# A change to a kernel

A Trainium2 kernel in raw Bass. Each change is traced through the code before it is run; then its result is given, and at the end why.

## The inputs

From the reference program:

~~~python
kernel_name = 'mk_cond_resid_d4_seqx_r8_6bd789'
~~~

The reference program's inputs, by name, type and shape:

~~~text
x: float32 [8, 128, 512]
itok_B_3_7: int32 [8]
pos_BxS: int32 [8, 128]
itok_B_0_7: int32 [8]
itok_B_0_23: int32 [8]
mask_BxS_bf1: bool [8, 128]
L0_cond_weight: float32 [8, 512, 512]
L1_cond_wq: float32 [512, 4096]
L1_cond_wk: float32 [512, 1024]
L1_cond_wv: float32 [512, 1024]
L1_cond_wo: float32 [4096, 512]
L1_cond_aq: float32 [8, 512, 16]
L1_cond_bq: float32 [8, 16, 4096]
L1_cond_ak: float32 [8, 512, 16]
L1_cond_bk: float32 [8, 16, 1024]
L1_cond_av: float32 [8, 512, 16]
L1_cond_bv: float32 [8, 16, 1024]
L1_cond_ao: float32 [8, 4096, 16]
L1_cond_bo: float32 [8, 16, 512]
L2_cond_A: float32 [8, 512, 16]
L2_cond_B: float32 [8, 16, 512]
L3_cond_W: float32 [512, 512]
L3_cond_b: float32 [512]
L3_cond_lora_As: float32 [32, 512, 16]
L3_cond_lora_Bs: float32 [32, 16, 512]
~~~

## The kernel

This version passes the check below. Parts that the changes do not touch are left out, as marked.

~~~python
from contextlib import ExitStack
import numpy as np
import concourse.bass as bass
from concourse import mybir
P = 128
F32 = mybir.dt.float32
F32R = mybir.dt.float32r
F16 = mybir.dt.float16
I32 = mybir.dt.int32
U8 = mybir.dt.uint8
ALU = mybir.AluOpType
ACT = mybir.ActivationFunctionType
# ... lines 13 to 21 left out
R_PACK = 16
P_SCALE = 4096.0
LORA_SCALE = 2.0
def program(nc, x, lora_ids, pos, attn_ids, slot_ids, mask, w0, wq, wk, wv, wo, aq, bq, ak, bk, av, bv, ao, bo,
            l2a, l2b, w3, b3, l3a, l3b, ident_c, causal_c, rope_c, gather_c, twin_c, out):
    B, T, HID = x.shape
    KC = HID // P
    D = P
    KVH = wk.shape[1] // D
    G = wq.shape[1] // wk.shape[1]
    R = aq.shape[2]
    NT = B * T
    assert R == R_PACK and KC * R * 2 == P
    HALF = B // 2
    HT = HALF * T
    PAIRS = B // 2
    GW = G * D
# ... lines 39 to 49 left out
    with whole:
        def sb(ctx, name, shape, dt=F32):
            return ctx.enter_context(nc.sbuf_tensor(name, shape, dt))
        def ps(ctx, name, shape, dt=F32):
            return ctx.enter_context(nc.psum_tensor(name, shape, dt))
        def sem(ctx, name):
            return ctx.enter_context(nc.semaphore(name))
        def project(pe, bank, w_hi, w_lo, b_pack, ax, cols, half):
# ... lines 58 to 62 left out
            for pair in range(PAIRS // 2):
                n = half * PAIRS // 2 + pair
                last = pe.matmul(bank[:, pair * 2 * T:(pair + 1) * 2 * T], b_pack[:, n, cols],
                                 ax[:, n * 2 * T:(n + 1) * 2 * T], start=False, stop=(pair == PAIRS // 2 - 1))
            return last
        res = sb(whole, "res", [P, B, HID])
# ... lines 69 to 73 left out
        raw_w = sb(whole, "raw_w", [P, KC, GW])
        raw_b = sb(whole, "raw_b", [P, PAIRS, GW])
        row_gather = sb(whole, "row_gather", [2 * R, 2, P])
        twin = sb(whole, "twin", [P, 3])
        l2b_sel = sb(whole, "l2b_sel", [P, HID])
        l2a_sel = sb(whole, "l2a_sel", [P, KC, B, R])
        l3a_sel = sb(whole, "l3a_sel", [P, KC, B, R])
        last_gathered = sem(whole, "last_gathered")
        w3_in = sem(whole, "w3_in")
        bo_in = sem(whole, "bo_in")
        l2_in = sem(whole, "l2_in")
        l3a_in = sem(whole, "l3a_in")
# ... lines 86 to 95 left out
        blk_hi = [sb(attn, "blk_hi0", [P, KC, GW], F32R)]
        blk_lo = [sb(attn, "blk_lo0", [P, KC, GW], F32R)]
        blk_b = [sb(attn, "blk_b0", [P, PAIRS, GW], F32R)]
# ... lines 99 to 101 left out
        UNITS = B
# ... lines 103 to 106 left out
        def load_block_w(dma, n):
            kind, cols = block_source(n)
            dma.dma_start(raw_w[:, :, :], (wk, wv, wq)[kind][:, cols].rearrange("(c p) n -> p c n", p=P)).then_inc(raw_w_in, 16)
        def load_block_b(dma, n):
            kind, cols = block_source(n)
            src = (bq_sel if kind == 2 else bkv_sel[:, :, kind, :])[:, :, cols]
            load_rows(dma, raw_b, src, raw_b_in)
        def load_rows(dma, pack, src, done):
            for quad in range(4):
                dma.dma_start(pack[32 * quad:32 * quad + 32, :, :], src.rearrange("(c two) r n -> (two r) c n", two=2)).then_inc(done, 16)
        with ExitStack() as c:
# ... lines 118 to 146 left out
            raw_hi_done = sem(c, "raw_hi_done")
            raw_lo_done = sem(c, "raw_lo_done")
# ... lines 149 to 167 left out
            with nc.Block() as block:
                @block.sync
                def _(sp):
                    sp.dma_start(id_rows[:, 0, :], lora_ids.rearrange("(a b) -> a b", a=1)).then_inc(lora_ids_in, 16)
                    sp.dma_start(res[:, 0, :], x[0]).then_inc(x_in[0], 16)
                    sp.wait_ge(lora_ids_in, 16)
                    for b in range(B):
# ... lines 175 to 178 left out
                        if b == 0:
                            for k in range(KC):
                                cols = slice(k * P, (k + 1) * P)
# ... lines 182 to 185 left out
                        if b + 1 < B:
                            sp.dma_start(res[:, b + 1, :], x[b + 1]).then_inc(x_in[b + 1], 16)
# ... lines 188 to 190 left out
                                         src[bass.DynSlice(pick, 1)].rearrange("a (c p) r -> p (a c) r", p=P)).then_inc(a_in[b], 16)
                        if b == 4:
                            sp.wait_ge(gathered_kv, 2 * B * 16)
                            load_block_w(sp, 0)
# ... lines 195 to 202 stand in the diff
                    pool.dma_start(mask_u8[:, :], mask.rearrange("b t -> (b t)").partition_broadcast(P)).then_inc(tables_in, 16)
                    pool.dma_start(causal[:, :], causal_c).then_inc(tables_in, 16)
                    pool.dma_start(rope_cols[:, :], rope_c).then_inc(tables_in, 16)
# ... lines 206 to 219 left out
                def _(pe):
                    def transposes(b):
# ... lines 222 to 224 left out
                        for j in range(TILES):
# ... lines 226 to 232 left out
                            for n in range(KC):
                                src = res[:, b, n * P:(n + 1) * P] if j == 0 else w0_raw[b % 2][:, n, (j - 1) * P:j * P]
                                mm = pe.matmul(ps_ring[m % 3][:, n * P:(n + 1) * P], src, ident[:, :], start=True, stop=True)
                            mm.then_inc(tile_ready, 1)
                    def product(b):
# ... lines 238 to 241 left out
                        for k in range(KC):
# ... lines 243 to 246 left out
                            mm = pe.matmul(ps_y[i][:, :], xt_lo[i][:, row], wt_hi[i][:, k, :], start=False, stop=(k == KC - 1))
                        mm.then_inc(y_ready, 1)
                    def turn_x1(b):
# ... lines 250 to 252 left out
                        for k in range(KC):
                            mm = pe.matmul(ps_x1[:, k, :], res[:, b, k * P:(k + 1) * P], ident[:, :], start=True, stop=True)
                        mm.then_inc(x1t_ready, 1)
                    def adapters(b):
# ... lines 257 to 262 left out
                        for k in range(KC):
                            pe.matmul(ps_a[:, :, :], x1t_hi[:, k, cols], a_hi[i][:, k, :, :], start=(k == 0), stop=False)
                            pe.matmul(ps_a[:, :, :], x1t_hi[:, k, cols], a_lo[i][:, k, :, :], start=False, stop=False)
                            mm = pe.matmul(ps_a[:, :, :], x1t_lo[:, k, cols], a_hi[i][:, k, :, :], start=False, stop=(k == KC - 1))
                        mm.then_inc(ax_ready, 1)
                    def turn_ax(b):
# ... lines 269 to 273 left out
                        for n in range(3):
                            mm = pe.matmul(ps_at[:, n, :], axn[b % 2][:, n, :, :, :].rearrange("p a b r -> p (a b r)"),
                                           ident_r[:, :], start=True, stop=True)
                        mm.then_inc(axt_ready, 1)
# ... lines 278 to 290 left out
                def _(act):
                    def split(b):
# ... lines 293 to 295 left out
                        for j in range(TILES):
                            m = TILES * b + j
                            act.wait_ge(tile_ready, m + 1)
                            act.activation(xt_hi[i][:, :] if j == 0 else wt_hi[i][:, j - 1, :], ps_ring[m % 3][:, :],
                                           ACT.Copy).then_inc(tile_hi_done, 1)
# ... lines 301 to 303 left out
                    def split_a(b):
# ... lines 305 to 307 left out
                        act.activation(a_hi[b % 2][:, :, :, :], a_raw[:, b, :, :, :], ACT.Copy).then_inc(a_hi_done, 1)
                    def copy_axt(b):
                        act.wait_ge(axt_ready, b + 1)
                        cols = slice(b * T, (b + 1) * T)
                        for n, dst in enumerate((axt[0], axt[1], axt_v)):
                            act.activation(dst[:, cols], ps_at[:, n, :], ACT.Copy).then_inc(axt_done, 1)
# ... lines 314 to 317 left out
                    act.activation(ident_r[:, :], ident[:, :], ACT.Copy).then_inc(ident_ready, 1)
                    act.activation(ident_h[:, :], ident[:, :], ACT.Copy).then_inc(ident_ready, 1)
                    split(0)
                    for b in range(B + 3):
# ... lines 322 to 336 left out
                        if b in (5, 6):
                            for k in range(2 * (b - 5), 2 * (b - 5) + 2):
                                act.activation(blk_hi[0][:, k, :], raw_w[:, k, :], ACT.Copy).then_inc(raw_hi_done, 1)
                        if b == B:
                            act.wait_ge(raw_b_in, 64)
                            for p in range(PAIRS):
                                act.activation(blk_b[0][:, p, :], raw_b[:, p, :], ACT.Copy).then_inc(raw_hi_done, 1)
                @block.vector
                def _(dve):
                    def split(b):
                        i = b % 2
                        for j in range(TILES):
                            m = TILES * b + j
                            hi, lo = (xt_hi[i][:, :], xt_lo[i][:, :]) if j == 0 else (wt_hi[i][:, j - 1, :], wt_lo[i][:, j - 1, :])
                            dve.wait_ge(tile_hi_done, m + 1)
                            dve.tensor_tensor(lo, ps_ring[m % 3][:, :], hi.bitcast(F32), ALU.subtract).then_inc(tile_lo_done, 1)
                    def add(b):
                        dve.wait_ge(y_ready, b + 1)
                        dve.tensor_tensor(res[:, b, :], ps_y[b % 2][:, :], res[:, b, :], ALU.add).then_inc(x1_done, 1)
                    def split_x1(b):
                        dve.wait_ge(x1t_hi_done, b + 1)
                        cols = slice(b * T, (b + 1) * T)
                        dve.tensor_tensor(x1t_lo[:, :, cols], ps_x1[:, :, :], x1t_hi[:, :, cols].bitcast(F32),
                                          ALU.subtract).then_inc(x1t_lo_done, 1)
                    def split_a(b):
                        dve.wait_ge(a_hi_done, b + 1)
                        dve.tensor_tensor(a_lo[b % 2][:, :, :, :], a_raw[:, b, :, :, :], a_hi[b % 2][:, :, :, :].bitcast(F32),
                                          ALU.subtract).then_inc(a_lo_done, 1)
                    def pack_ax(b):
# ... lines 366 to 370 left out
                        for quad in (0, 2):
                            dve.tensor_copy(axn[i][:, :, quad, i, :], ps_a[:, :, :]).then_inc(axn_done, 1)
                        dve.wait_ge(axn_done, 4 * b + 2)
                        for quad in (1, 3):
                            dve.tensor_tensor(axn[i][:, :, quad, i, :], ps_a[:, :, :],
                                              axn[i][:, :, 0, i, :].bitcast(F32), ALU.subtract).then_inc(axn_done, 1)
# ... lines 377 to 381 left out
                    def angles(quarter, part):
                        if part == 0:
# ... lines 384 to 387 left out
                            step(dve.tensor_scalar(ang[:, :], pos_i[:, :], rope_cols[:, 0:1], None, ALU.mult))
                            step(dve.tensor_scalar(turns[:, :], ang[:, :], 1.0 / TWO_PI, quarter, ALU.mult, ALU.add))
                            step(dve.tensor_scalar(turns[:, :], turns[:, :], MAGIC, -MAGIC, ALU.add, ALU.add))
                        elif part == 1:
                            for share in (PI_A, PI_B):
                                step(dve.scalar_tensor_tensor(ang[:, :], turns[:, :], -share, ang[:, :], ALU.mult, ALU.add))
                        else:
                            step(dve.scalar_tensor_tensor(ang[:, :], turns[:, :], -PI_C, ang[:, :], ALU.mult, ALU.add))
                            if quarter:
                                step(dve.tensor_scalar(ang[:, :], ang[:, :], TWO_PI / 4, None, ALU.add))
                            step(dve.tensor_scalar(ang[:, :], ang[:, :], PI_LIMIT, -PI_LIMIT, ALU.min, ALU.max))
                    def mask_table():
                        mb = maskbias[:, :, :].rearrange("p b t -> p (b t)")
# ... lines 401 to 416 stand in the diff
                        elif b < 6:
                            angles(0.25, b - 3)
                        elif b == 6:
                            mask_table()
                        elif b == 7:
                            block_lo(0, 2)
# ... lines 423 to 425 left out
                    for b in range(B + 3):
                        if b + 1 < B:
                            split(b + 1)
                        if b < B:
                            tables(b)
                            add(b)
                        if 1 <= b <= B:
                            split_x1(b - 1)
                            split_a(b - 1)
                        if 2 <= b <= B + 1:
# ... lines 436 to 443 stand in the diff
        ao_raw = sb(late, "ao_raw", [P, B, G, R])
        kt = sb(late, "kt", [P, NT])
        v_hi3 = sb(late, "v_hi3", [P, B, D], F32R)
# ... lines 447 to 454 left out
        def load_wq(dma, g):
            dma.dma_start(raw_w[:, :, :], wq[:, bass.DynSlice(g * GW, GW)].rearrange("(c p) n -> p c n", p=P)).then_inc(wq_in, 16)
        def load_bq(dma, g, h):
            for quad in range(4):
                dma.dma_start(raw_b[32 * quad:32 * quad + 32, 2 * h:2 * h + 2, :],
                              bq_sel.rearrange("(c two) r n -> (two r) c n", two=2)[:, 2 * h:2 * h + 2, bass.DynSlice(g * GW, GW)]
# ... lines 461 to 465 left out
        def load_kv(dma, g, h):
            one = bass.DynSlice(g, 1)
            cols, half = slice(h * HT, (h + 1) * HT), slice(h * HALF, (h + 1) * HALF)
# ... lines 469 to 471 left out
        with ExitStack() as c:
            blk_hi.append(sb(c, "blk_hi1", [P, KC, GW], F32R))
            blk_lo.append(sb(c, "blk_lo1", [P, KC, GW], F32R))
            blk_b.append(sb(c, "blk_b1", [P, PAIRS, GW], F32R))
# ... lines 476 to 478 left out
            k_sin = [sb(c, f"k_sin{i}", [P, HT]) for i in range(2)]
            kr = [sb(c, f"kr{i}", [P, HT]) for i in range(2)]
            ps_p = [ps(c, f"ps_p{i}", [P, GW]) for i in range(4)]
# ... lines 482 to 487 stand in the diff
            v_out = [sem(c, f"v_out{i}") for i in range(2)]
            k_mult = sem(c, "k_mult")
            k_done = sem(c, "k_done")
            k_out = [sem(c, f"k_out{i}") for i in range(2)]
            BLOCKS = 2 * VB
            VU = VB * UNITS
# ... lines 494 to 499 stand in the diff
                        if n < VU:
                            h, b = divmod(n, UNITS)
                            sp.wait_ge(v_lo_done, n + 1)
                            g = slice(h * GW // D, (h + 1) * GW // D)
# ... lines 504 to 510 left out
                        blk, u = divmod(n, UNITS)
                        if u == KC - 1:
                            sp.wait_ge(raw_lo_done, UNITS * blk + KC)
                            if blk + 2 <= BLOCKS:
                                load_block_w(sp, blk + 2)
                            else:
                                load_wq(sp, 1)
                        if u == UNITS - 1:
                            sp.wait_ge(raw_lo_done, UNITS * (blk + 1))
# ... lines 520 to 534 left out
                def _(act):
                    for n in range(BLOCKS * UNITS):
                        blk, u = divmod(n, UNITS)
                        i = (blk + 1) % 2
                        if u == 0:
                            act.wait_ge(raw_w_in, 16 * (blk + 2))
                            if blk >= 1:
                                act.wait_ge(p_ready, UNITS * blk)
                        if u == KC:
                            act.wait_ge(raw_b_in, 64 * (blk + 2))
                        if u < KC:
                            act.activation(blk_hi[i][:, u, :], raw_w[:, u, :], ACT.Copy).then_inc(raw_hi_done, 1)
                        else:
                            act.activation(blk_b[i][:, u - KC, :], raw_b[:, u - KC, :], ACT.Copy).then_inc(raw_hi_done, 1)
                        if n < VU:
                            act.wait_ge(p_ready, n + 1)
                            if n >= 2:
                                act.wait_ge(v_out[n % 2], 32 * (n // 2))
                            act.activation(v_hi[n % 2][:, :], ps_p[n % 4][:, :], ACT.Copy).then_inc(v_hi_done, 1)
# ... lines 554 to 559 stand in the diff
                            i = (blk + 1) % 2
                            dve.wait_ge(raw_hi_done, n + 1)
                            if u < KC:
                                dve.tensor_tensor(blk_lo[i][:, u, :], raw_w[:, u, :], blk_hi[i][:, u, :].bitcast(F32),
                                                  ALU.subtract).then_inc(raw_lo_done, 1)
                            else:
                                p = u - KC
                                dve.tensor_tensor(blk_b[i][low, p, :], raw_b[low, p, :], blk_b[i][low, p, :].bitcast(F32),
                                                  ALU.subtract).then_inc(raw_lo_done, 1)
                        if n == 2:
                            dve.tensor_scalar(cos_t[:, :], cos_t[:, :], rope_cols[:, 1:2], None, ALU.mult).then_inc(scaled, 1)
                            dve.tensor_scalar(sin_t[:, :], sin_t[:, :], rope_cols[:, 2:3], None, ALU.mult).then_inc(scaled, 1)
                        if n == VU:
                            dve.wait_ge(scaled, 2)
                        if n < VU:
                            dve.wait_ge(v_hi_done, n + 1)
                            dve.tensor_tensor(v_lo[n % 2][:, :], ps_p[n % 4][:, :], v_hi[n % 2][:, :].bitcast(F32),
                                              ALU.subtract).then_inc(v_lo_done, 1)
                        else:
# ... lines 579 to 584 left out
                            dve.tensor_tensor(k_cos[i][:, :], ps_p[n % 4][:, :], cos_t[:, tok], ALU.mult).then_inc(k_mult, 1)
                            for to, at in ((0, 64), (64, 0)):
                                dve.tensor_tensor(k_sin[i][to:to + 64, :], ps_p[n % 4][at:at + 64, :], sin_t[to:to + 64, tok],
                                                  ALU.mult).then_inc(k_mult, 1)
                @block.gpsimd
                def _(pool):
# ... lines 591 to 595 left out
                    for m in range(VU + G):
# ... lines 597 to 601 left out
                        pool.tensor_tensor(rotated, k_cos[i][:, :], k_sin[i][:, :], ALU.add).then_inc(k_done, 1)
                @block.tensor
                def _(pe):
                    for n in range(BLOCKS * UNITS + G):
                        blk, u = divmod(n, UNITS)
                        i = blk % 2
                        if u == 0 and blk >= 1:
                            pe.wait_ge(raw_lo_done, UNITS * blk)
# ... lines 610 to 613 left out
                        if n < VU:
                            tok = slice(u * T, (u + 1) * T)
                            o = ps_p[n % 4][:, :]
                            for k in range(KC):
# ... lines 618 to 623 stand in the diff
                            project(pe, ps_p[n % 4], blk_hi[i], blk_lo[i], blk_b[i], axt[0], head, 0).then_inc(p_ready, 1)
                        else:
                            head = slice(u // 2 * D, (u // 2 + 1) * D)
                            project(pe, ps_p[n % 4], blk_hi[i], blk_lo[i], blk_b[i], axt[1], head, n % 2).then_inc(p_ready, 1)
        with ExitStack() as c:
            wq_raw, bq_raw, wq_hi, wq_lo, bq_pack = raw_w, raw_b, blk_hi[0], blk_lo[0], blk_b[0]
            wo_hi = sb(c, "wo_hi", [P, G, HID], F32R)
            wo_lo = sb(c, "wo_lo", [P, G, HID], F32R)
            ao_pack = sb(c, "ao_pack", [P, B, G, 2, R], F32R)
# ... lines 633 to 688 left out
            with nc.Block() as block:
# ... lines 690 to 828 left out
                def _(dve):
# ... lines 830 to 840 left out
                    def bq_lo_part(n, p):
                        dve.wait_ge(bq_hi_done, n)
                        lo = slice(P // 2, P)
# ... lines 844 to 858 left out
                    def add(t, b):
                        dve.wait_ge(out_ready, t + 1)
                        dve.tensor_tensor(res[:, b, :], ps_out[:, :], res[:, b, :], ALU.add).then_inc(res_done, 1)
                        dve.tensor_tensor(axo[:, b, :], ps_ao[0:2 * R, 0:T], axo[:, b, :], ALU.add).then_inc(axo_done, 1)
# ... lines 863 to 911 left out
                def _(pe):
                    def queries(n, half, h, weights=None):
# ... lines 914 to 918 left out
                        project(pe, ps_q[h % 2], wq_hi, wq_lo, bq_pack, axt[0], slice(h * D, (h + 1) * D), half).then_inc(q_ready, 1)
                    def scores(t, g, b):
# ... lines 921 to 926 left out
                        at = (b % HALF) * T
                        for h in range(G):
                            mm = pe.matmul(ps_s[b % 2][:, h, :], qt[:, half, h, at:at + T], kt[:, b * T:(b + 1) * T], start=True, stop=True)
                        mm.then_inc(s_ready, 1)
                    def turn(t, b):
# ... lines 932 to 934 left out
                        for h in range(G):
                            pe.matmul(ps_t[:, h * T:(h + 1) * T], p_hi[:, h, :], ident_h[:, :], start=True, stop=False)
                            mm = pe.matmul(ps_t[:, h * T:(h + 1) * T], p_lo[:, h, :], ident_h[:, :], start=False, stop=True)
                        mm.then_inc(t_ready, 1)
# ... lines 939 to 946 left out
                    def outputs(t, g, b):
# ... lines 948 to 962 left out
                        for h in range(G):
# ... lines 964 to 966 left out
                            mm = pe.matmul(ps_ao[0:2 * R, 0:T], w, ot_lo[:, q], start=False, stop=(h == G - 1))
                        mm.then_inc(out_ready, 1)
                    def slots(g, first, last):
                        for b in range(B):
                            t = B * g + b
                            scores(t, g, b)
                            if b < HALF:
                                queries(t, 1, b, None if first else (G * g, PAIRS * g))
                            elif not last:
                                queries(t, 0, b - HALF, (G * g + b - HALF + 1, PAIRS * g + 2))
                            if not first or b >= 1:
                                turn(t - 1, (b - 1) % B)
                            if not first or b >= 2:
                                outputs(t - 2, g - 1 if b < 2 else g, (b - 2) % B)
                            if not first or b >= 1:
# ... lines 982 to 989 left out
        attn.close()
        with ExitStack() as c:
            bo_pack = sb(c, "bo_pack", [P, PAIRS, HID], F32R)
# ... lines 993 to 1002 stand in the diff
            mm_sb = sb(c, "mm_sb", [P, 2 * R])
# ... lines 1004 to 1016 stand in the diff
            ps_turn = [ps(c, f"ps_turn{i}", [P, HID]) for i in range(3)]
            ps_h = [ps(c, f"ps_h{i}", [P, 512]) for i in range(2)]
            l3b_in = sem(c, "l3b_in")
            bias_in = sem(c, "bias_in")
            axo_ready = sem(c, "axo_ready")
            axo_hi_done = sem(c, "axo_hi_done")
            axo_lo_done = sem(c, "axo_lo_done")
            turn_ready = sem(c, "turn_ready")
            turn_hi_done = sem(c, "turn_hi_done")
            turn_lo_done = sem(c, "turn_lo_done")
            l2a_hi_done = sem(c, "l2a_hi_done")
            l2a_lo_done = sem(c, "l2a_lo_done")
            l3a_hi_done = sem(c, "l3a_hi_done")
            l3a_lo_done = sem(c, "l3a_lo_done")
            bo_hi_done = sem(c, "bo_hi_done")
            bo_lo_done = sem(c, "bo_lo_done")
            wide_ready = sem(c, "wide_ready")
            wide_done = sem(c, "wide_done")
            m_ready = sem(c, "m_ready")
            m_done = sem(c, "m_done")
            m_out = sem(c, "m_out")
# ... lines 1038 to 1043 stand in the diff
            m_lo_done = sem(c, "m_lo_done")
            l3b_hi_done = sem(c, "l3b_hi_done")
            l3b_lo_done = sem(c, "l3b_lo_done")
            h_ready = sem(c, "h_ready")
            own_done = sem(c, "own_done")
            h_hi_done = sem(c, "h_hi_done")
            h_lo_done = sem(c, "h_lo_done")
# ... lines 1051 to 1057 stand in the diff
                    load_rows(sp, l3b_raw, l3b_sel, l3b_in)
                    sp.dma_start(bias3[:, :], b3.partition_broadcast(P)).then_inc(bias_in, 16)
                    sp.wait_ge(m_done, PAIRS)
# ... lines 1061 to 1072 stand in the diff
                def _(pe):
                    def turn(n, tiles):
                        if n >= 3:
                            pe.wait_ge(turn_lo_done, n - 2)
                        for k, tile in enumerate(tiles):
                            mm = pe.matmul(ps_turn[n % 3][:, k * P:(k + 1) * P], tile, ident[:, :], start=True, stop=True)
                        mm.then_inc(turn_ready, 1)
                    def wide(n):
                        if n >= 3:
# ... lines 1082 to 1096 stand in the diff
                        return o, mm
                    pe.wait_ge(w3_in, 48)
                    for i in range(2):
                        pe.matmul(ps_h[i][:, :], row_gather[:, i, :], axo[:, i:B:2, :], start=True, stop=True).then_inc(axo_ready, 1)
                    for k in range(KC):
                        turn(k, [raw_w[:, o, k * P:(k + 1) * P] for o in range(KC)])
                    pe.wait_ge(l2_in, 32 * B)
                    turn(L2B, [l2b_sel[:, k * P:(k + 1) * P] for k in range(KC)])
                    pe.wait_ge(axo_lo_done, 2)
                    pe.wait_ge(l3a_in, 16 * B)
                    for k in range(KC):
# ... lines 1108 to 1151 stand in the diff
                    def tile(n):
# ... lines 1153 to 1270 stand in the diff
                        pool.tensor_tensor(res[:, b, :], res[:, b, :], bias3[:, :], ALU.add).then_inc(bias_done, 1)
_INS = ["x", "itok_B_3_7", "pos_BxS", "itok_B_0_7", "itok_B_0_23", "mask_BxS_bf1", "L0_cond_weight", "L1_cond_wq",
        "L1_cond_wk", "L1_cond_wv", "L1_cond_wo", "L1_cond_aq", "L1_cond_bq", "L1_cond_ak", "L1_cond_bk", "L1_cond_av",
        "L1_cond_bv", "L1_cond_ao", "L1_cond_bo", "L2_cond_A", "L2_cond_B", "L3_cond_W", "L3_cond_b",
        "L3_cond_lora_As", "L3_cond_lora_Bs"]
def constants():
# ... lines 1277 to 1286 left out
    twin = np.stack([(np.arange(P) // R_PACK) % 2 == i for i in range(2)] + [-(np.arange(P) // (2 * R_PACK) % 2)], 1).astype(np.float32)
# ... lines 1288 to 1304 left out
~~~

## The check

Each version is built for the chip and then run in the instruction-level simulator with its race detector on. The run must end, and the outputs must be finite and agree with the reference within bounds. A version can fail by a data race, a semaphore race, a deadlock, NaN or inf, wrong values, a read of memory that it has not written, or a refusal by the build. The simulator fills memory that was never written with NaN and refuses most reads of bytes that still belong to an earlier tile. The race detector takes semaphore waits and drains, with what follows from them, as order. Queue order serves between TensorE's matmuls and transposes, except in the row-tile case below; on another engine it does not order a compute instruction's write after an earlier compute instruction's read, whatever the distance. It also counts as data races, when nothing orders them, two engines on one PSUM bank and 32-partition quadrant, reads included; two matmuls from different row tiles of one tiling mode into one bank and quadrant; and two Pool instructions in which different Q7 cores both read or both write the same 16 partitions, the cores being counted from each operand's start partition. A wait on an engine's compute instruction covers its earlier compute instructions. Most reads of SBUF or PSUM bytes last written under another tensor's name are refused, padding included.

## Change 1, to the kernel above

~~~diff
--- before.py
+++ after.py
@@ -195,8 +195,6 @@
                             load_block_b(sp, 0)
                     sp.wait_ge(raw_lo_done, KC)
                     load_block_w(sp, 1)
-                    sp.wait_ge(raw_lo_done, UNITS)
-                    load_block_b(sp, 1)
                 @block.gpsimd
                 def _(pool):
                     pool.dma_start(pos_i[:, :], pos.rearrange("b t -> (b t)").partition_broadcast(P)).then_inc(tables_in, 16)
@@ -401,16 +399,10 @@
                         step(dve.tensor_scalar(mb, mask_u8[:, :], -NEG, NEG, ALU.mult, ALU.add))
                         step(dve.tensor_tensor(maskbias[:, :, :], maskbias[:, :, :], causal[:, :].unsqueeze(1).broadcast_to([P, B, T]), ALU.min))
                     def block_lo(first, last):
-                        low = slice(P // 2, P)
-                        for u in range(first, last):
-                            dve.wait_ge(raw_hi_done, u + 1)
-                            if u < KC:
-                                dve.tensor_tensor(blk_lo[0][:, u, :], raw_w[:, u, :], blk_hi[0][:, u, :].bitcast(F32),
-                                                  ALU.subtract).then_inc(raw_lo_done, 1)
-                            else:
-                                p = u - KC
-                                dve.tensor_tensor(blk_b[0][low, p, :], raw_b[low, p, :], blk_b[0][low, p, :].bitcast(F32),
-                                                  ALU.subtract).then_inc(raw_lo_done, 1)
+                        for k in range(first, last):
+                            dve.wait_ge(raw_hi_done, k + 1)
+                            dve.tensor_tensor(blk_lo[0][:, k, :], raw_w[:, k, :], blk_hi[0][:, k, :].bitcast(F32),
+                                              ALU.subtract).then_inc(raw_lo_done, 1)
                     def tables(b):
                         if b < 3:
                             angles(0.0, b)
@@ -436,8 +428,6 @@
                             pack_ax(b - 2)
                         if b == B:
                             block_lo(2, KC)
-                        if b == B + 1:
-                            block_lo(KC, UNITS)
         late = ExitStack()
         late.__enter__()
         wo_raw = sb(late, "wo_raw", [P, G, HID])
@@ -482,6 +472,7 @@
             raw_hi_done = sem(c, "raw_hi_done2")
             raw_lo_done = sem(c, "raw_lo_done2")
             p_ready = sem(c, "p_ready")
+            first_packs = sem(c, "first_packs")
             v_hi_done = sem(c, "v_hi_done")
             v_lo_done = sem(c, "v_lo_done")
             scaled = sem(c, "scaled")
@@ -494,6 +485,8 @@
             with nc.Block() as block:
                 @block.sync
                 def _(sp):
+                    sp.wait_ge(first_packs, PAIRS)
+                    load_block_b(sp, 1)
                     load_wo(sp, 0)
                     for n in range(BLOCKS * UNITS):
                         i = n % 2
@@ -554,6 +547,9 @@
                 @block.vector
                 def _(dve):
                     low = slice(P // 2, P)
+                    for p in range(PAIRS):
+                        dve.tensor_tensor(blk_b[0][low, p, :], raw_b[low, p, :], blk_b[0][low, p, :].bitcast(F32),
+                                          ALU.subtract).then_inc(first_packs, 1)
                     for n in range(BLOCKS * UNITS + G):
                         blk, u = divmod(n, UNITS)
                         if blk < BLOCKS:
@@ -618,6 +614,8 @@
                                 pe.matmul(o, x1t_hi[:, k, tok], blk_hi[i][:, k, :], start=(k == 0), stop=False)
                                 pe.matmul(o, x1t_hi[:, k, tok], blk_lo[i][:, k, :], start=False, stop=False)
                                 pe.matmul(o, x1t_lo[:, k, tok], blk_hi[i][:, k, :], start=False, stop=False)
+                            if blk == 0 and u % 2 == 0:
+                                pe.wait_ge(first_packs, u // 2 + 1)
                             pe.matmul(o, axt_v[:, tok], blk_b[i][:, u // 2, :], start=False, stop=True).then_inc(p_ready, 1)
                         elif blk == BLOCKS:
                             head = slice(u * D, (u + 1) * D)
@@ -993,10 +991,10 @@
             axo_pack = sb(c, "axo_pack", [P, B, T], F32R)
             w3t_hi = sb(c, "w3t_hi", [P, KC, HID], F32R)
             w3t_lo = sb(c, "w3t_lo", [P, KC, HID], F32R)
-            l2b_hi = sb(c, "l2b_hi", [P, KC, PAIRS, 4, 2 * R], F32R)
-            l2b_lo = sb(c, "l2b_lo", [P, KC, PAIRS, 4, 2 * R], F32R)
-            l3a_hi = sb(c, "l3a_hi", [P, KC, PAIRS, 4, 2 * R], F32R)
-            l3a_lo = sb(c, "l3a_lo", [P, KC, PAIRS, 4, 2 * R], F32R)
+            l2b_hi = sb(c, "l2b_hi", [P, KC, B * R], F32R)
+            l2b_lo = sb(c, "l2b_lo", [P, KC, B * R], F32R)
+            l3a_hi = sb(c, "l3a_hi", [P, KC, B * R], F32R)
+            l3a_lo = sb(c, "l3a_lo", [P, KC, B * R], F32R)
             l2a_hi = sb(c, "l2a_hi", [P, KC, B * R], F32R)
             l2a_lo = sb(c, "l2a_lo", [P, KC, B * R], F32R)
             cm = sb(c, "cm", [P, HID])
@@ -1004,13 +1002,13 @@
             c_raw = sb(c, "c_raw", [P, PAIRS, HID])
             c_pack = sb(c, "c_pack", [P, PAIRS, HID], F32R)
             m_raw = sb(c, "m_raw", [P, PAIRS, 2 * R])
-            m_pack = sb(c, "m_pack", [P, PAIRS, 4, 2 * R], F32R)
+            m_pack = sb(c, "m_pack", [P, PAIRS, 2 * R], F32R)
             l3b_raw = sb(c, "l3b_raw", [P, PAIRS, HID])
             l3b_pack = sb(c, "l3b_pack", [P, PAIRS, HID], F32R)
             bias3 = sb(c, "bias3", [P, HID])
             x2t_hi = sb(c, "x2t_hi", [P, B, KC, T], F32R)
             x2t_lo = sb(c, "x2t_lo", [P, B, KC, T], F32R)
-            own = [sb(c, f"own{i}", [P, 2, T]) for i in range(2)]
+            own = [sb(c, f"own{i}", [2 * R, 2, T]) for i in range(2)]
             h2_pack = sb(c, "h2_pack", [P, B, T], F32R)
             h3_pack = sb(c, "h3_pack", [P, B, T], F32R)
             ps_wide = [ps(c, f"ps_wide{i}", [P, HID]) for i in range(3)]
@@ -1038,6 +1036,8 @@
             m_in = sem(c, "m_in")
             c_out = sem(c, "c_out")
             c_in = sem(c, "c_in")
+            c_ready = sem(c, "c_ready")
+            c_done = sem(c, "c_done")
             c_hi_done = sem(c, "c_hi_done")
             c_lo_done = sem(c, "c_lo_done")
             m_hi_done = sem(c, "m_hi_done")
@@ -1051,7 +1051,6 @@
             bias_done = sem(c, "bias_done")
             y_out = sem(c, "y_out")
             L2B, X2 = KC, KC + 1
-            CW = B
             with nc.Block() as block:
                 @block.sync
                 def _(sp):
@@ -1061,12 +1060,12 @@
                     sp.dma_start(m_rows.rearrange("b r n -> (b r) n"), mm_sb[:, :]).then_inc(m_out, 16)
                     sp.wait_ge(m_out, 16)
                     load_rows(sp, m_raw, m_rows, m_in)
-                    sp.wait_ge(wide_done, CW + 1)
+                    sp.wait_ge(c_done, 1)
                     sp.dma_start(c_rows.rearrange("b r n -> (b r) n"), cm[:, :]).then_inc(c_out, 16)
                     sp.wait_ge(c_out, 16)
                     load_rows(sp, c_raw, c_rows, c_in)
                     for b in range(B):
-                        sp.wait_ge(wide_done, CW + 1 + b + 1)
+                        sp.wait_ge(wide_done, B + b + 1)
                         sp.dma_start(out[b], res[:, b, :]).then_inc(y_out, 16)
                     sp.wait_ge(y_out, 16 * B)
                 @block.tensor
@@ -1082,15 +1081,15 @@
                             pe.wait_ge(wide_done, n - 2)
                         return ps_wide[n % 3][:, :]
                     def narrow(n, hi, lo):
-                        o = ps_h[n % 2][:, 0:2 * T]
+                        o = ps_h[n % 2][0:2 * R, 0:2 * T]
                         pair = n % PAIRS
+                        rows = slice(2 * R * pair, 2 * R * (pair + 1))
                         both = slice(2 * pair, 2 * pair + 2)
                         pe.wait_ge(turn_lo_done, X2 + 2 * pair + 2)
                         if n >= 2:
                             pe.wait_ge(own_done, n - 1)
                         for k in range(KC):
-                            w_hi = hi[:, k, pair, :, :].rearrange("p q r -> p (q r)")
-                            w_lo = lo[:, k, pair, :, :].rearrange("p q r -> p (q r)")
+                            w_hi, w_lo = hi[:, k, rows], lo[:, k, rows]
                             pe.matmul(o, w_hi, x2t_hi[:, both, k, :], start=(k == 0), stop=False)
                             pe.matmul(o, w_hi, x2t_lo[:, both, k, :], start=False, stop=False)
                             mm = pe.matmul(o, w_lo, x2t_hi[:, both, k, :], start=False, stop=(k == KC - 1 and n < PAIRS))
@@ -1108,44 +1107,45 @@
                         mm = pe.matmul(ps_h[0][:, 0:P], l2a_sel[:, k, :, :].rearrange("p b r -> p (b r)"),
                                        l3a_sel[:, k, :, :].rearrange("p b r -> p (b r)"), start=(k == 0), stop=(k == KC - 1))
                     mm.then_inc(m_ready, 1)
-                    pe.wait_ge(bo_lo_done, 1)
-                    for b in range(B):
-                        pe.matmul(wide(b), axo_pack[:, b, :], bo_pack[:, b // 2, :], start=True, stop=True).then_inc(wide_ready, 1)
-                    o = wide(CW)
+                    o = ps_h[1][:, :]
                     pe.wait_ge(l2a_lo_done, 1)
-                    pe.wait_ge(turn_lo_done, KC)
                     for k in range(KC):
+                        pe.wait_ge(turn_lo_done, k + 1)
                         pe.matmul(o, l2a_hi[:, k, :], w3t_hi[:, k, :], start=(k == 0), stop=False)
                         pe.matmul(o, l2a_hi[:, k, :], w3t_lo[:, k, :], start=False, stop=False)
                         pe.matmul(o, l2a_lo[:, k, :], w3t_hi[:, k, :], start=False, stop=False)
                     for k in range(KC):
                         mm = pe.matmul(o[:, k * P:(k + 1) * P], l2a_sel[:, k, :, :].rearrange("p b r -> p (b r)"), ident[:, :],
                                        start=False, stop=(k == KC - 1))
-                    mm.then_inc(wide_ready, 1)
+                    mm.then_inc(c_ready, 1)
+                    for b in range(B):
+                        pe.wait_ge(bo_lo_done, b // 2 + 1)
+                        pe.matmul(wide(b), axo_pack[:, b, :], bo_pack[:, b // 2, :], start=True, stop=True).then_inc(wide_ready, 1)
                     for b in range(B):
                         pe.wait_ge(wide_done, b + 1)
                         turn(X2 + b, [res[:, b, k * P:(k + 1) * P] for k in range(KC)])
                     pe.wait_ge(m_done, PAIRS)
+                    pe.wait_ge(c_done, 1)
                     for pair in range(PAIRS):
                         o, mm = narrow(pair, l2b_hi, l2b_lo)
                         mm.then_inc(h_ready, 1)
-                    pe.wait_ge(l3a_lo_done, 4)
+                    pe.wait_ge(l3a_lo_done, 1)
                     pe.wait_ge(m_lo_done, 1)
                     for pair in range(PAIRS):
                         o, mm = narrow(PAIRS + pair, l3a_hi, l3a_lo)
-                        pe.wait_ge(h_lo_done, pair + 1)
-                        pe.matmul(o, m_pack[:, pair, :, :].rearrange("p q r -> p (q r)"), h2_pack[:, 2 * pair:2 * pair + 2, :],
+                        pe.wait_ge(h_lo_done, 2 * pair + 2)
+                        pe.matmul(o, m_pack[:, pair, :], h2_pack[:, 2 * pair:2 * pair + 2, :],
                                   start=False, stop=True).then_inc(h_ready, 1)
                     for b in range(B):
-                        o = wide(CW + 1 + b)
+                        o = wide(B + b)
                         for k in range(KC):
                             pe.matmul(o, x2t_hi[:, b, k, :], w3t_hi[:, k, :], start=(k == 0), stop=False)
                             pe.matmul(o, x2t_hi[:, b, k, :], w3t_lo[:, k, :], start=False, stop=False)
                             pe.matmul(o, x2t_lo[:, b, k, :], w3t_hi[:, k, :], start=False, stop=False)
-                        pe.wait_ge(c_lo_done, 1)
+                        pe.wait_ge(c_lo_done, b // 2 + 1)
                         pe.matmul(o, h2_pack[:, b, :], c_pack[:, b // 2, :], start=False, stop=False)
-                        pe.wait_ge(l3b_lo_done, 1)
-                        pe.wait_ge(h_lo_done, PAIRS + b // 2 + 1)
+                        pe.wait_ge(l3b_lo_done, b // 2 + 1)
+                        pe.wait_ge(h_lo_done, 2 * (PAIRS + b // 2) + 2)
                         pe.matmul(o, h3_pack[:, b, :], l3b_pack[:, b // 2, :], start=False, stop=True).then_inc(wide_ready, 1)
                 @block.scalar
                 def _(act):
@@ -1153,118 +1153,104 @@
                         act.wait_ge(turn_ready, n + 1)
                         return ps_turn[n % 3]
                     def pack_hi(n, pack):
-                        pair = n % PAIRS
+                        both = slice(2 * (n % PAIRS), 2 * (n % PAIRS) + 2)
                         act.wait_ge(own_done, n + 1)
-                        act.activation(pack[:, 2 * pair:2 * pair + 2, :], own[n % 2][:, :, :], ACT.Copy).then_inc(h_hi_done, 1)
+                        for at in (0, 64):
+                            act.activation(pack[at:at + 32, both, :], own[n % 2][:, :, :], ACT.Copy).then_inc(h_hi_done, 1)
+                    act.wait_ge(l2_in, 32 * B)
+                    act.activation(l2a_hi[:, :, :], l2a_sel[:, :, :, :].rearrange("p k b r -> p k (b r)"), ACT.Copy).then_inc(l2a_hi_done, 1)
                     for i in range(2):
                         act.wait_ge(axo_ready, i + 1)
                         act.activation(axo_pack[:, i:B:2, :], ps_h[i][:, :].rearrange("p (b t) -> p b t", t=T), ACT.Copy).then_inc(axo_hi_done, 1)
                     for k in range(KC):
                         act.activation(w3t_hi[:, k, :], tile(k)[:, :], ACT.Copy).then_inc(turn_hi_done, 1)
-                        if k == 1:
-                            act.wait_ge(bo_in, 64)
-                            act.activation(bo_pack[:, :, :], raw_b[:, :, :], ACT.Copy).then_inc(bo_hi_done, 1)
-                    bank = tile(L2B)[:, :].rearrange("p (k c r) -> p k c r", k=KC, c=PAIRS)
-                    for quad in range(4):
-                        act.activation(l2b_hi[:, :, :, quad, :], bank, ACT.Copy).then_inc(turn_hi_done, 1)
-                    act.activation(l2a_hi[:, :, :], l2a_sel[:, :, :, :].rearrange("p k b r -> p k (b r)"), ACT.Copy).then_inc(l2a_hi_done, 1)
+                    act.activation(l2b_hi[:, :, :].rearrange("p k n -> p (k n)"), tile(L2B)[:, :], ACT.Copy).then_inc(turn_hi_done, 1)
+                    act.wait_ge(bo_in, 64)
+                    for pair in range(PAIRS):
+                        act.activation(bo_pack[:, pair, :], raw_b[:, pair, :], ACT.Copy).then_inc(bo_hi_done, 1)
+                    act.wait_ge(l3a_in, 16 * B)
+                    act.activation(l3a_hi[:, :, :], l3a_sel[:, :, :, :].rearrange("p k b r -> p k (b r)"), ACT.Copy).then_inc(l3a_hi_done, 1)
+                    act.wait_ge(l3b_in, 64)
                     for b in range(B):
                         act.activation(x2t_hi[:, b, :, :].rearrange("p c n -> p (c n)"), tile(X2 + b)[:, :], ACT.Copy).then_inc(turn_hi_done, 1)
-                        if b == 0:
-                            act.wait_ge(l3a_in, 16 * B)
-                        if b < 4:
-                            act.activation(l3a_hi[:, :, :, b, :], l3a_sel[:, :, :, :].rearrange("p k (c two) r -> p k c (two r)", two=2),
-                                           ACT.Copy).then_inc(l3a_hi_done, 1)
+                        if b % 2:
+                            act.activation(l3b_pack[:, b // 2, :], l3b_raw[:, b // 2, :], ACT.Copy).then_inc(l3b_hi_done, 1)
+                    act.wait_ge(m_in, 64)
+                    act.activation(m_pack[:, :, :], m_raw[:, :, :], ACT.Copy).then_inc(m_hi_done, 1)
+                    act.wait_ge(c_in, 64)
                     for pair in range(PAIRS):
                         pack_hi(pair, h2_pack)
-                        if pair == 0:
-                            act.wait_ge(m_in, 64)
-                            for quad in range(4):
-                                act.activation(m_pack[:, :, quad, :], m_raw[:, :, :], ACT.Copy).then_inc(m_hi_done, 1)
-                        if pair == 1:
-                            act.wait_ge(c_in, 64)
-                            act.activation(c_pack[:, :, :], c_raw[:, :, :], ACT.Copy).then_inc(c_hi_done, 1)
-                        if pair == 2:
-                            act.wait_ge(l3b_in, 64)
-                            act.activation(l3b_pack[:, :, :], l3b_raw[:, :, :], ACT.Copy).then_inc(l3b_hi_done, 1)
+                        act.activation(c_pack[:, pair, :], c_raw[:, pair, :], ACT.Copy).then_inc(c_hi_done, 1)
                     for pair in range(PAIRS):
                         pack_hi(PAIRS + pair, h3_pack)
                 @block.vector
                 def _(dve):
                     low = slice(P // 2, P)
-                    def tile(n):
-                        dve.wait_ge(turn_hi_done, n + 1 if n < L2B else n + 4)
-                        return ps_turn[n % 3]
                     def add(n, dst):
                         dve.wait_ge(wide_ready, n + 1)
                         dve.tensor_tensor(dst, ps_wide[n % 3][:, :], dst, ALU.add).then_inc(wide_done, 1)
                     def own_columns(n, scale):
                         dve.wait_ge(h_ready, n + 1)
                         if n >= 2:
-                            dve.wait_ge(h_hi_done, n - 1)
-                            dve.wait_ge(h_lo_done, n - 1)
-                        dve.scalar_tensor_tensor(own[n % 2][:, :, :], ps_h[n % 2][:, 0:2 * T].rearrange("p (a t) -> p a t", t=T), scale,
-                                                 twin[:, 0:2].unsqueeze(2).broadcast_to([P, 2, T]), ALU.mult, ALU.mult).then_inc(own_done, 1)
-                    def rest(pack, value):
-                        return dve.scalar_tensor_tensor(pack, pack.bitcast(F32), twin[:, 2:3], value, ALU.mult, ALU.add)
+                            dve.wait_ge(h_hi_done, 2 * (n - 1))
+                            dve.wait_ge(h_lo_done, 2 * (n - 1))
+                        dve.scalar_tensor_tensor(own[n % 2][:, :, :], ps_h[n % 2][0:2 * R, 0:2 * T].rearrange("p (a t) -> p a t", t=T), scale,
+                                                 twin[0:2 * R, 0:2].unsqueeze(2).broadcast_to([2 * R, 2, T]), ALU.mult, ALU.mult).then_inc(own_done, 1)
                     def pack_lo(n, pack):
                         both = slice(2 * (n % PAIRS), 2 * (n % PAIRS) + 2)
-                        dve.wait_ge(h_hi_done, n + 1)
-                        rest(pack[:, both, :], own[n % 2][:, :, :]).then_inc(h_lo_done, 1)
-                    def low_half(pack, raw):
-                        return dve.tensor_tensor(pack[low], raw[low], pack[low].bitcast(F32), ALU.subtract)
-                    for i in range(2):
-                        dve.wait_ge(axo_hi_done, i + 1)
-                        rest(axo_pack[:, i:B:2, :], ps_h[i][:, :].rearrange("p (b t) -> p b t", t=T)).then_inc(axo_lo_done, 1)
-                    for k in range(KC):
-                        tile(k)
-                        dve.tensor_tensor(w3t_lo[:, k, :], ps_turn[k % 3][:, :], w3t_hi[:, k, :].bitcast(F32), ALU.subtract).then_inc(turn_lo_done, 1)
-                        if k == 2:
-                            dve.wait_ge(bo_hi_done, 1)
-                            low_half(bo_pack, raw_b).then_inc(bo_lo_done, 1)
-                    for b in range(B):
-                        add(b, res[:, b, :])
+                        dve.wait_ge(h_hi_done, 2 * (n + 1))
+                        for at in (32, 96):
+                            dve.tensor_tensor(pack[at:at + 32, both, :], own[n % 2][:, :, :],
+                                              pack[0:32, both, :].bitcast(F32), ALU.subtract).then_inc(h_lo_done, 1)
+                    def low_half(pack, raw, pair, hi_done, lo_done):
+                        dve.wait_ge(hi_done, pair + 1)
+                        dve.tensor_tensor(pack[low, pair, :], raw[low, pair, :], pack[low, pair, :].bitcast(F32), ALU.subtract).then_inc(lo_done, 1)
                     dve.wait_ge(l2a_hi_done, 1)
                     dve.tensor_tensor(l2a_lo[:, :, :], l2a_sel[:, :, :, :].rearrange("p k b r -> p k (b r)"), l2a_hi[:, :, :].bitcast(F32),
                                       ALU.subtract).then_inc(l2a_lo_done, 1)
-                    bank = tile(L2B)[:, :].rearrange("p (k c r) -> p k c r", k=KC, c=PAIRS)
-                    for quad in range(4):
-                        lo = dve.tensor_tensor(l2b_lo[:, :, :, quad, :], bank, l2b_hi[:, :, :, quad, :].bitcast(F32), ALU.subtract)
-                    lo.then_inc(turn_lo_done, 1)
+                    for i in range(2):
+                        dve.wait_ge(axo_hi_done, i + 1)
+                        dve.scalar_tensor_tensor(axo_pack[:, i:B:2, :], axo_pack[:, i:B:2, :].bitcast(F32), twin[:, 2:3],
+                                                 ps_h[i][:, :].rearrange("p (b t) -> p b t", t=T), ALU.mult, ALU.add).then_inc(axo_lo_done, 1)
+                    for k in range(KC):
+                        dve.wait_ge(turn_hi_done, k + 1)
+                        dve.tensor_tensor(w3t_lo[:, k, :], ps_turn[k % 3][:, :], w3t_hi[:, k, :].bitcast(F32), ALU.subtract).then_inc(turn_lo_done, 1)
+                    dve.wait_ge(turn_hi_done, L2B + 1)
+                    dve.tensor_tensor(l2b_lo[:, :, :].rearrange("p k n -> p (k n)"), ps_turn[L2B % 3][:, :],
+                                      l2b_hi[:, :, :].rearrange("p k n -> p (k n)").bitcast(F32), ALU.subtract).then_inc(turn_lo_done, 1)
                     dve.wait_ge(m_ready, 1)
                     for pair in range(PAIRS):
                         rows = slice(2 * R * pair, 2 * R * (pair + 1))
                         dve.tensor_copy(mm_sb[rows, :], ps_h[0][rows, rows]).then_inc(m_done, 1)
-                    dve.wait_ge(wide_ready, CW + 1)
-                    dve.tensor_copy(cm[:, :], ps_wide[CW % 3][:, :]).then_inc(wide_done, 1)
-                    for b in range(B):
-                        tile(X2 + b)
+                    for pair in range(PAIRS):
+                        low_half(bo_pack, raw_b, pair, bo_hi_done, bo_lo_done)
+                    dve.wait_ge(c_ready, 1)
+                    dve.tensor_copy(cm[:, :], ps_h[1][:, :]).then_inc(c_done, 1)
+                    for b in range(B):
+                        add(b, res[:, b, :])
+                    for b in range(B):
+                        dve.wait_ge(turn_hi_done, X2 + b + 1)
                         dve.tensor_tensor(x2t_lo[:, b, :, :].rearrange("p c n -> p (c n)"), ps_turn[(X2 + b) % 3][:, :],
                                           x2t_hi[:, b, :, :].rearrange("p c n -> p (c n)").bitcast(F32), ALU.subtract).then_inc(turn_lo_done, 1)
+                    dve.wait_ge(m_hi_done, 1)
+                    dve.tensor_tensor(m_pack[low, :, :], m_raw[low, :, :], m_pack[low, :, :].bitcast(F32), ALU.subtract).then_inc(m_lo_done, 1)
                     for pair in range(PAIRS):
                         own_columns(pair, 1.0)
                         pack_lo(pair, h2_pack)
-                        if pair == 0:
-                            dve.wait_ge(m_hi_done, 4)
-                            for quad in range(4):
-                                lo = dve.tensor_tensor(m_pack[low, :, quad, :], m_raw[low, :, :], m_pack[low, :, quad, :].bitcast(F32), ALU.subtract)
-                            lo.then_inc(m_lo_done, 1)
-                    dve.wait_ge(c_hi_done, 1)
-                    low_half(c_pack, c_raw).then_inc(c_lo_done, 1)
                     for pair in range(PAIRS):
                         own_columns(PAIRS + pair, LORA_SCALE)
                         pack_lo(PAIRS + pair, h3_pack)
-                    dve.wait_ge(l3b_hi_done, 1)
-                    low_half(l3b_pack, l3b_raw).then_inc(l3b_lo_done, 1)
-                    for b in range(B):
+                    for b in range(B):
+                        if b % 2 == 0:
+                            low_half(c_pack, c_raw, b // 2, c_hi_done, c_lo_done)
+                            low_half(l3b_pack, l3b_raw, b // 2, l3b_hi_done, l3b_lo_done)
                         dve.wait_ge(bias_done, b + 1)
-                        add(CW + 1 + b, res[:, b, :])
+                        add(B + b, res[:, b, :])
                 @block.gpsimd
                 def _(pool):
-                    for quad in range(4):
-                        pool.wait_ge(l3a_hi_done, quad + 1)
-                        pool.tensor_tensor(l3a_lo[:, :, :, quad, :], l3a_sel[:, :, :, :].rearrange("p k (c two) r -> p k c (two r)", two=2),
-                                           l3a_hi[:, :, :, quad, :].bitcast(F32), ALU.subtract).then_inc(l3a_lo_done, 1)
+                    pool.wait_ge(l3a_hi_done, 1)
+                    pool.tensor_tensor(l3a_lo[:, :, :], l3a_sel[:, :, :, :].rearrange("p k b r -> p k (b r)"),
+                                       l3a_hi[:, :, :].bitcast(F32), ALU.subtract).then_inc(l3a_lo_done, 1)
                     pool.wait_ge(bias_in, 16)
                     for b in range(B):
                         pool.wait_ge(turn_ready, X2 + b + 1)
~~~

### Trace

1. The diff, in order.
- First block, SP: the `raw_lo_done >= UNITS` wait and `load_block_b(sp, 1)` leave.
- First block, DVE: `block_lo` keeps only the `raw_w` residuals; the `blk_b[0][low]` part leaves, as does its call at `b == B + 1`.
- Second block: new semaphore `first_packs`; SP waits for it and loads pack 1; DVE makes the four `blk_b[0]` residuals; PE waits for them.
- Tail, shapes: `l2b_*`, `l3a_*` lose the fourfold copy, `m_pack` becomes [P, PAIRS, 32], `own` becomes [32, 2, T].
- Tail, semaphores: `c_ready`, `c_done` are new; `CW` leaves and `wide_done` counts shift to `B + b`.
- PE: `narrow` writes `ps_h[n % 2][0:32, 0:2T]`; the C product moves from `ps_wide` to `ps_h[1]`.
- ACT, DVE: reordered, with `bo_pack`, `c_pack` and `l3b_pack` per pair and `h_hi_done`, `h_lo_done` counting two per n; Pool: one subtraction in place of four.

2. Constants. `axo[:, i:B:2, :]` fills 512 columns. `KC * R * 2 == P` with R = 16 gives KC = 4. `l2a_sel` as B*R stationary columns feeding 128 rows gives B = 8, PAIRS = 4, T = 128, UNITS = 8, HID = 512.

3. Can pack 1 overwrite `raw_b` under a reader? ACT reads `raw_b` for pack 0 in the first block. DVE reads its low half at the top of the second. SP waits `first_packs >= 4`, one increment per pair, before its four DMAs. The remaining order is the boundary between blocks, on which block 0's `blk_hi[0]` and `blk_lo[0]` already travel to PE. `raw_b_in` stands at 64 after pack 0 and reaches 128 with pack 1; ACT waits `64 * (0 + 2) = 128` at u = 4. The count agrees.

4. Does PE see the finished `blk_b[0]`? At u = 0, 2, 4, 6 it waits 1, 2, 3, 4 and reads pair u//2; odd u reuses the pair already covered. ACT first rewrites `blk_b[0]` in blk = 1, after `p_ready >= 8`, and PE's eighth product follows its wait for 4. The DVE write is thus ordered before the ACT write. The DVE prologue has no wait, so it cannot hold up SP or PE.

5. First block afterwards: `block_lo(0, 2)` and `block_lo(2, KC)` wait 1, 2 and 3, 4 on `raw_hi_done`, given by ACT at b = 5 and 6. SP waits KC = 4, which is now the total. No wait for 8 is left in that block's printed lines; the second block uses `raw_lo_done2`.

6. Is `ps_h[1]` free for the C product? Its former content is read by ACT (`axo_hi_done`) and by DVE (`axo_lo_done`). PE has passed `pe.wait_ge(axo_lo_done, 2)`. While C is written DVE may read `ps_h[0]` for `mm_sb`, which is another bank. `cm` is copied after `c_ready`; `narrow(1)` is the next writer, behind `pe.wait_ge(c_done, 1)`. `narrow(0)` takes `ps_h[0]` behind `m_done >= 4`. The bank is clean.

7. C operands: `l2a_hi` and `l2a_lo` are covered by `l2a_lo_done`, whose DVE producer waited `l2a_hi_done`. `w3t_*[k]` is covered by `turn_lo_done >= k + 1`. k = 0 uses start=True on all 512 columns, and the later matmuls add, so identity products in 128-column pieces land on set bits, as the Trainium skill's PSUM page describes.

8. The narrow result by hand, pair 1. `rows = 32:64` selects adapters 2 and 3 from a (b r) axis of 128, giving M = 32, N = 256. The L2B transpose has layout k*128 + (b r), exactly `[P, KC, B*R]` flattened. Rows 0-15 of the output belong to adapter 2, rows 16-31 to adapter 3; `twin[0:32, 0:2]` keeps the first for column block 0 and the second for block 1. The mask is right without replication.

9. Does the pack equal the old one? ACT writes hi into partitions 0-31 and 64-95; DVE writes `own - hi` into 32-63 and 96-127. The old `twin[:, 2:3]` scheme gave residuals in the same odd quads. `c_pack`, `m_pack` and `l3b_pack` hold hi, hi, lo, lo, so all four products appear once. All 128 partitions are written before PE reads.

10. Legality: the DVE inputs `own` and `pack[0:32]` both start in quadrant 0, so the two-SBUF-input hazard of the Trainium skill's VectorE page does not arise. Outputs start at 32 and 96. A shifted DVE output already appears in `k_sin`. ACT shifts 0 to 64 over 32 partitions, aligned to a quadrant; the Trainium skill does not state a ban on that. An M = 32 output already appears at `ps_ao[0:2 * R, 0:T]`. The contraction stays at 128, so no new row tile arises.

11. Counts on `own`. n = 0: `own_done` 1, ACT adds two, DVE waits 2, adds two. n = 2: DVE waits `2 * (n - 1) = 2` on both before overwriting `own[0]`, and these are n = 0's. n = 7 waits 12, the end of n = 5. The same-engine read of `own` by `pack_lo` is ordered through ACT's `own_done` wait and `h_hi_done`. PE waits `2 * pair + 2` for h2 and up to 16 for h3; DVE produces 16.

12. `ps_wide`: n = 0..7, then 8..15. n = 8 waits `wide_done >= 6`, which frees bank 2 after n = 5. SP waits 9..16, matching `add(B + b)`. The second add of `res[b]` follows `bias_done`, which follows `turn_ready`, which follows the first add's `wide_done`.

13. `ps_turn`: DVE gives four W3 and one L2B increments, then eight. Turn 5 waits 3, and turn 12 waits 10. Pair 3 of `narrow` waits 5 + 8 = 13, the total.

14. Deadlock search in the tail. ACT: `l2_in`, l2a, axo, W3, L2B, bo, l3a, x2t with l3b, m, then `c_in`. DVE: l2a, axo, W3, L2B, m copies, bo residuals, cm, adds, x2t, m residual. PE's C product needs l2a and W3; its bo product needs `bo_lo_done`, before which DVE needs only `m_ready`. ACT's `c_in` wait depends on SP, which needs `m_done` and `c_done`, both made by DVE before it asks ACT for `h_hi_done`. In the final loop b = 0 makes c and l3b pair 0 before `add(8)`; b = 2 makes pair 1, and PE at b = 2 waits 2. PE has run b = 0 and 1 already. No cycle closes. The loads behind `l2_in`, `l3a_in` and `bo_in` are issued in omitted lines, but PE or ACT needed the same totals before.

15. Pool: one subtraction after `l3a_hi_done`, all operands from partition 0; PE waits `l3a_lo_done >= 1`. Every tail tensor that changes size shrinks, so no space is lost.

16. Weighing: no fault was met. The riskiest access is the C product in `ps_h[1]`, closed by `axo_lo_done >= 2` before it and `c_done` after it. Next is `raw_b` across the block boundary, closed by `first_packs`. The residual doubt is ACT's shifted partition write. The forecast is a pass.

Verdict before the run: it passes the check (chance of passing: 88 in 100).

### Result

The version passed the check.

## Why change 1 passed

A near version failed with a data race:

~~~text
RaceCondition: Single-core race (core 0)
READ(l2a_sel) without proper synchronization with prior op WRITE(l2a_sel) that updates l2_in to 32, but this READ only waited on l2_in >= 0. The prior op is SDMA packets on HWDGE queue of SP (qSPDynamicHW) engines 0,1,2,3,4,5,6,7,8,9,10,11,12,13,14,15 (#308 on engine 0).
Prior Instruction I-3039 :  SP DMACopy out=[dt.float32@l2a_sel_set:[[512, 128], [128, 4], [1, 16]], R64[SP_bcreg0_lo:SP_bcreg0_hi]] in=[dt.float32@in_L2_cond_A_set:R[SP_tmp_3036][[16, 128], [2048, 4], [1, 16]], R64[SP_bcreg0_lo:SP_bcreg0_hi]] queue=qSPDynamicHW mode=Copy oob_is_err=True cce_op=AluOpType.bypass single_packet=False ant_dge_precooked=True  update:S[l2_in]+=16
[cut]
~~~

From that version to this one:

~~~diff
--- before.py
+++ after.py
@@ -1158,4 +1158,5 @@
                         for at in (0, 64):
                             act.activation(pack[at:at + 32, both, :], own[n % 2][:, :, :], ACT.Copy).then_inc(h_hi_done, 1)
+                    act.wait_ge(l2_in, 32 * B)
                     act.activation(l2a_hi[:, :, :], l2a_sel[:, :, :, :].rearrange("p k b r -> p k (b r)"), ACT.Copy).then_inc(l2a_hi_done, 1)
                     for i in range(2):
~~~

The read most easily broken is ACT's copy of `l2a_sel` into `l2a_hi`, which the change moves to the head of the tail's ACT queue. SP's DMAs write `l2a_sel` and signal `l2_in`.

Before the change this copy followed `tile(L2B)`. That helper waits for `turn_ready`, and PE gives that increment only after `pe.wait_ge(l2_in, 32 * B)`, so the loads were ordered before the copy through PE. At the head of the queue nothing of PE's stands in front. The new `act.wait_ge(l2_in, 32 * B)`, 256 with B = 8, replaces that order. DVE's `l2a_lo` subtraction reads the same tensor and inherits it through `l2a_hi_done`.

The near version differs by this line alone. Its message reports a READ of `l2a_sel` that waited only on `l2_in >= 0`, against SP's DMA I-3039, which raises `l2_in` to 32. The reader is cut off. It is likely ACT's copy, the first read left bare; DVE's subtraction, which has only `l2a_hi_done` before it, is bare for the same missing wait.

The deciding rule is the check's: semaphore waits make order. The Trainium skill's DMA page agrees that landed data is known only by the completion semaphore. The full total is needed because I-3039's 32 is only part of 256.

The trace in hindsight. The forecast was right. Steps 6 and 11 to 14 close the reused banks, the counts and the deadlock search.

The riskiest read was listed but not tested. Step 7 orders `l2a_hi` and `l2a_lo` for PE without asking who fills `l2a_sel` before ACT reads it. Step 14 lists `l2_in` only in its deadlock search, and step 16 ranks other accesses as riskiest.

Step 14 is false where it says "before which DVE needs only `m_ready`": `low_half` also waits `hi_done >= pair + 1`, so `bo_hi_done` 1 to 4, behind ACT's `bo_in` wait of 64. No cycle follows.

Step 3 rests on the block boundary for ACT's earlier `raw_b` reads. The pass settles step 10's doubt about shifted ACT output for the simulator only; on a chip, not run.

To carry over. When a read of DMA-filled data moves ahead of a wait that ordered it through another engine, find the DMA's semaphore and check that a wait for its full total now stands before the moved read.
